# A change to a kernel

A Trainium2 kernel in raw Bass. Each change is traced through the code before it is run; then its result is given, and at the end why.

## The kernel

This version passes the check below. Parts that the changes do not touch are left out, as marked.

~~~python
import numpy as np
import concourse.bass as bass
from concourse import mybir
from contextlib import ExitStack
B, T, C, H = 16, 128, 128, 16
D = C // H
CTX = 96
XH = 64
# ... lines 9 to 14 stand in the diff
LN_EPS = 1e-5
COS_EPS = 1e-8
NORM_FLOOR = 1e-30
# ... lines 18 to 23 stand in the diff
def need(eng, sem, value):
    if isinstance(value, int) and value <= 0:
        return
# ... lines 27 to 33 stand in the diff
            return ctx.enter_context(nc.sbuf_tensor(name, shape, dt))
# ... lines 35 to 41 stand in the diff
        ident_r = sb("ident_r", [128, 128], F32R)
# ... lines 43 to 46 left out
        ones = sb("ones", [128, 128])
        sum_halves = sb("sum_halves", [128, 128])
        minus_half = sb("minus_half", [128, GB, 2])
        ln_eps = sb("ln_eps", [128, GB])
# ... lines 51 to 56 left out
        w_out0 = sb("w_out0", [128, C])
        bo0 = sb("bo0", [128, C])
# ... lines 59 to 65 stand in the diff
        btx = sb("btx", [128, 1])
        wqx = sb("wqx", [128, C])
# ... lines 68 to 72 left out
        bv1 = sb("bv1", [128, C])
# ... lines 74 to 88 stand in the diff
        cs = sb("cs", [128, 2, CTX])
        xT = sb("xT", [128, 2, 128])
        cT = sb("cT", [CTX, 2, 128])
        qg = sb("qg", [128, 2, UN, 128])
# ... lines 93 to 97 left out
        probs = sb("probs", [128, 4, HU, 128])
# ... lines 99 to 105 left out
        xb = sb("xb", [128, 2, C])
        y = sb("y", [128, 2, C])
        st = sb("st", [128, 2, 6])
        mv = sb("mv", [128, 2, 2])
        ve = sb("ve", [128, 2, 1])
        rs = sb("rs", [128, 2, 1])
        xgT = qg[:].rearrange("p h b c -> p h (b c)")
# ... lines 113 to 119 stand in the diff
        cosw = w1_raw[:, 5120:6144].rearrange("p (h b c) -> p h b c", h=2, b=GB)
        nrm = sb("nrm", [128, 2, GB, 2])
        rn = sb("rn", [128, 2, GB, 2])
        gst = sb("gst", [128, 2, GB, 6])
        gmv = sb("gmv", [128, 2, GB, 2])
        gve = sb("gve", [128, 2, GB])
        grs = sb("grs", [128, 2, GB])
        in_hi = sb("in_hi", [128, B * 128], F32R)
        in_lo = sb("in_lo", [128, B * 128], F32R)
# ... lines 129 to 131 left out
        left, hot, coef1, coef2 = (choice[:, k] for k in range(4))
        sm = sb("sm", [128, B])
        sm2 = sb("sm2", [128, B])
        g1 = sb("g1", [128, B])
# ... lines 136 to 138 left out
        cpT = w1_raw[:, 4096:4608].rearrange("p (b c) -> p b c", b=GB)
# ... lines 140 to 145 stand in the diff
        s_w1 = sem("s_w1")
# ... lines 147 to 159 stand in the diff
        FRONT = 16 * (len(front_sp) + len(front_act))
        first_sp = [(causal[:], a["causal"]), (bv0[:], rows(a["L0_attn_b_qkv"][2 * C:3 * C])),
                    (w_out0[:], a["L0_attn_w_out"])]
        first_act = [(sel[:], a["sel"]), (bq0[:], column(a["L0_attn_b_qkv"][0:C])),
                     (bk0[:], column(a["L0_attn_b_qkv"][C:2 * C])), (bo0[:], rows(a["L0_attn_b_out"]))]
# ... lines 165 to 173 stand in the diff
                   (raw[0:2 * E0, 6, :], a["L0_ffn_b1"].rearrange("e (k h) -> (e k) h", k=2)),
                   (raw[0:2 * E1, 7, :], a["L1_ffn_b1"].rearrange("e (k h) -> (e k) h", k=2)),
                   (ctx_all[:].rearrange("p (b c) -> p b c", b=B), a["ctx_768"].rearrange("b p c -> p b c")),
# ... lines 177 to 191 stand in the diff
            def __init__(self, wq, wk, wv, wo, bq, bk, bv, bo, causal, cross):
                self.wq, self.wk, self.wv, self.wo, self.bq = wq, wk, wv, wo, bq
                self.bk, self.bv, self.bo, self.causal, self.cross = bk, bv, bo, causal, cross
        class Attention:
            def __init__(self, name, layers, before):
# ... lines 197 to 250 left out
        class Round:
            def __init__(self, name, gates, first, w2, b1, b2, coef, kind):
# ... lines 253 to 265 left out
                self.boost_lo = sem(name + "_boost_lo") if kind == "boost" else None
                self.boostTs = sem(name + "_boostTs") if kind == "boost" else None
                self.tail = sem(name + "_tail") if kind != "boost" else None
                self.mv = sem(name + "_mv") if kind != "boost" else None
# ... lines 270 to 275 stand in the diff
        boosting = Round("r0", gates0, 0, w2_0, b1_0, b2_0, coef1, "boost")
        fusing = Round("r1", gates0, 0, w2_0, b1_0, b2_0, coef2, "fuse")
        later = Attention("a1", [Layer(wT[:, 2, :], wT[:, 3, :], wT[:, 4, :], wT[:, 5, :],
# ... lines 279 to 286 stand in the diff
            for l in range(len(p.layers)):
# ... lines 288 to 290 left out
                last = l + 1 == len(p.layers)
# ... lines 292 to 299 left out
        def groups(eng, step):
            step(0)
            with eng.Fori(1, NG, 1) as i:
                step(i)
# ... lines 304 to 391 left out
        TURNED = ((XH, C), (XH, CTX), (C, C), (C, C), (C, C), (C, C), (2 * E0, 128), (2 * E1, 128))
        def turned(k):
            rows, cols = TURNED[k]
            return bank[k // 4][0:cols, (k % 4) * 128:(k % 4) * 128 + rows]
        def turn_weights(pe):
            pe.wait_ge(s_late, LATE)
            pe.wait_ge(first.exp, UN * B)
            for k, (rows, cols) in enumerate(TURNED):
                last = nc.tensor.transpose(turned(k), raw[0:rows, k, 0:cols], ident[0:rows, 0:rows])
# ... lines 401 to 408 stand in the diff
        def attention_act(act, p):
            if p.before:
                act.wait_ge(*p.before)
            def step(i, par, l):
# ... lines 413 to 460 left out
        def attention_dve(dve, p, tail=None):
# ... lines 462 to 464 left out
            def step(i, par, l):
                n = 1 - par
                for g in range(UN):
# ... lines 468 to 482 left out
                    if g == 0 and real(i - 2, p.n):
# ... lines 484 to 487 left out
                        nc.vector.reduce_sum(heads, parts.rearrange("p h k d -> p h d k"), AX).then_inc(p.o_norm, 1)
                        dve.wait_ge(p.o_norm, 2 * i - 3)
                        nc.vector.tensor_tensor(heads, heads, rden[:, par, :].unsqueeze(2).broadcast_to([128, H, D]),
                                                ALU.mult).then_inc(p.o_norm, 1)
# ... lines 492 to 498 stand in the diff
                        dve.wait_ge(p.qkv, i + 2)
# ... lines 500 to 503 left out
                    if g == 2 and real(i + 1, p.n):
                        layer, _ = place(p, i + 1, l)
# ... lines 506 to 528 left out
        def attention_pool(pool, p, norms=None):
            if p.before:
                pool.wait_ge(*p.before)
            def step(i, par, l):
# ... lines 533 to 536 left out
                if real(i + 2, p.n):
                    layer, b = place(p, i + 2, l)
                    if layer is not p.layers[0]:
                        pool.wait_ge(p.x, i + 3 - B)
# ... lines 541 to 549 stand in the diff
                                            ALU.subtract).then_inc(s_split, 1)
# ... lines 551 to 557 stand in the diff
                    need(pool, p.pv, 4 * i)
                    for side in range(2):
                        ins = nc.gpsimd.tensor_tensor(padded(1 - par, side, 0), by_side(v_f32[:, 1 - par, :], side),
# ... lines 561 to 576 left out
                if norms and isinstance(i, int) and i == 3:
                    pool.wait_ge(fusing.x, NG)
            sequences(pool, p, step)
# ... lines 580 to 586 stand in the diff
                for h in range(2):
                    pe.wait_ge(x, n if i + h >= 2 else n - B + GB * (i + h + 1))
# ... lines 589 to 591 left out
                    for b in range(GB):
                        last = nc.tensor.transpose(bank[4 * h + 1][0:CTX, cols(b)],
# ... lines 594 to 663 left out
            def weights(i):
                for h in range(2):
                    act.wait_ge(p.R, i + h + 1)
                    for b in range(GB):
                        ins = nc.scalar.activation(cosw[:, h, b, :], bank[4 * h + 2][:, cols(b)], ACT.Copy,
                                                   scale=rn[:, h, b, 0:1])
                    ins.then_inc(p.weights, 1)
            def keep(i):
                for h in range(2):
                    act.wait_ge(p.T1, i + h + 1)
                    need(act, p.logits, i + h - 1)
                    need(act, p.low, i + h - 1)
                    nc.scalar.activation(x1T[:, h, :], bank[4 * h + 3][:], ACT.Copy).then_inc(p.x1T, 1)
                for h in range(2):
                    nc.scalar.activation(in_hi[:, bass.ts(i + h, GB * 128)], bank[4 * h + 3][:],
                                         ACT.Copy).then_inc(p.kept, 1)
# ... lines 680 to 827 left out
                def up(e):
                    k = i * n + e
                    need(pe, p.h, 2 * (k - 1))
                    group = bass.ts(i, GB * 128)
                    for c in range(2):
                        at = (p.first + e) * FH + c * 128
                        dst = bank[2 * (e % 2) + c][:]
                        nc.tensor.matmul(dst, w1_hi[:, at:at + 128], in_hi[:, group], start=True, stop=False)
                        nc.tensor.matmul(dst, w1_lo[:, at:at + 128], in_hi[:, group], start=False, stop=False)
                        nc.tensor.matmul(dst, w1_hi[:, at:at + 128], in_lo[:, group],
                                         start=False, stop=True).then_inc(p.up, 1)
                def down(e):
                    k = i * n + e
                    pe.wait_ge(p.h, 2 * (k + 1))
                    need(pe, p.acc, k - 1)
                    for b in range(GB):
                        for c in range(2):
                            last = nc.tensor.matmul(bank[4 + e % 2][:, cols(b)], hid[:, e % 2, c, cols(b)],
                                                    p.w2[:, e, c, :], start=(c == 0), stop=(c == 1))
                    last.then_inc(p.down, 1)
# ... lines 848 to 901 left out
        def experts_dve(dve, p):
# ... lines 903 to 913 left out
            def normalise(dst, src, m):
                dve.wait_ge(p.rstd, 2 * m)
                for b in range(GB):
                    ins = nc.vector.tensor_scalar(dst[:, b, :], src[:, b, :], gmv[:, 0, b, 0:1],
                                                  grs[:, 0, b:b + 1], ALU.subtract, ALU.mult)
                return ins
# ... lines 920 to 926 stand in the diff
                        nc.vector.scalar_tensor_tensor(
                            total[:], eo_all[:, bass.ts(i, GB * C)].rearrange("p (a b) -> p a b", a=GB), 0.5, kept,
                            ALU.mult, ALU.add).then_inc(p.boost, 1)
# ... lines 930 to 999 left out
        def experts_pool(pool, p):
# ... lines 1001 to 1018 left out
            def step(i):
                need(pool, p.cT, i)
                flat = p.coef[:].rearrange("p a b -> p (a b)")[:, bass.ts(i, GB * E1)]
                nc.gpsimd.tensor_copy(cpad[:, :, 0:n],
                                      flat.rearrange("p (a b) -> p a b", a=GB)[:, :, 0:n]).then_inc(p.padded, 1)
                if real(i - 1, NG):
                    norms(i - 1)
                    if p.kind == "boost":
                        low_boosted(i - 1)
                elif p.kind == "fuse":
                    low_boosted(NG - 1)
                else:
                    pool.wait_ge(p.gates.chain, p.gates.chained[1])
            groups(pool, step)
# ... lines 1033 to 1038 stand in the diff
            for dst, src in front_sp:
                sp.dma_start(dst, src).then_inc(s_front, 16)
            for dst, src in first_sp:
                sp.dma_start(dst, src).then_inc(s_first, 16)
            for dst, src in tokens_sp:
                sp.dma_start(dst, src).then_inc(s_tokens, 16)
# ... lines 1045 to 1055 stand in the diff
            attention_pe(pe, first)
            pe.wait_ge(s_wT, 1)
            gates_pe(pe, gates0)
# ... lines 1059 to 1066 stand in the diff
                act.dma_start(dst, src).then_inc(s_front, 16)
            for dst, src in first_act:
                act.dma_start(dst, src).then_inc(s_first, 16)
            for dst, src in w1_act:
                act.dma_start(dst, src).then_inc(s_w1, 16)
            attention_act(act, first)
            gates_act(act, gates0)
# ... lines 1074 to 1089 stand in the diff
            nc.vector.memset(cpad[:], 0.0)
# ... lines 1091 to 1104 left out
            nc.vector.memset(sm2[:], 0.0).then_inc(s_const, 1)
            attention_dve(dve, first)
            dve.wait_ge(s_late, LATE)
# ... lines 1108 to 1115 stand in the diff
            attention_pool(pool, first)
            pool.wait_ge(s_late, LATE)
# ... lines 1118 to 1130 stand in the diff
    h = p // D
# ... lines 1132 to 1134 left out
    return {
        "ident": np.eye(128, dtype=np.float32),
        "causal": np.where(p[:, None] >= p[None, :], 0.0, -BIG).astype(np.float32),
# ... lines 1138 to 1143 stand in the diff
    from concourse.bass_utils import run_bass_kernel_spmd as _run
    nc = _bacc.Bacc("TRN2", target_bir_lowering=False, num_devices=1)
    arrays, aps = {}, {}
    given = {name: np.ascontiguousarray(inputs[name]) for name in _INS}
    for name, v in {**given, **constants()}.items():
# ... lines 1149 to 1154 stand in the diff
~~~

## The check

Each version is built for the chip and then run in the instruction-level simulator with its race detector on. The run must end, and the outputs must be finite and agree with the reference within bounds. A version can fail by a data race, a semaphore race, a deadlock, NaN or inf, wrong values, a read of memory that it has not written, or a refusal by the build. The simulator fills memory that was never written with NaN and refuses most reads of bytes that still belong to an earlier tile.

## Change 1, to the kernel above

~~~diff
--- before.py
+++ after.py
@@ -9,6 +9,13 @@
 FH = 256
 E0, E1 = 8, 16
 GB = 4
+XS = 132
+TOP = 3
+SLOT = 128
+NT = B * TOP + E1 - 1
+QUADS = (NT + 3) // 4
+PACK = 2 * FH + 2 + C
+ROUND = 8388608.0
 NG = B // GB
 HU = 4
 UN = H // HU
@@ -18,6 +25,8 @@
 BIG = 1e30
 F32 = mybir.dt.float32
 F32R = mybir.dt.float32r
+BF16 = mybir.dt.bfloat16
+I32 = mybir.dt.int32
 ALU = mybir.AluOpType
 ACT = mybir.ActivationFunctionType
 AX = mybir.AxisListType.X
@@ -27,7 +36,7 @@
     eng.wait_ge(sem, value)
 def real(b, n):
     return not isinstance(b, int) or 0 <= b < n
-def decoder(nc, a, out):
+def decoder(nc, a, out, slot_x, slot_y):
     ctx = ExitStack()
     with ctx:
         def sb(name, shape, dt=F32):
@@ -35,7 +44,7 @@
         def sem(name):
             return ctx.enter_context(nc.semaphore(name))
         bank = [ctx.enter_context(nc.psum_tensor(f"bank{n}", [128, 512], F32)) for n in range(8)]
-        x_all = sb("x_all", [128, B * C])
+        x_all = sb("x_all", [128, B * XS])
         ctx_all = sb("ctx_all", [128, B * CTX])
         ident = sb("ident", [128, 128])
         causal = sb("causal", [128, 128])
@@ -59,7 +68,6 @@
         raw = sb("raw", [128, 8, 128])
         wT = sb("wT", [128, 8, 128])
         b1_0 = wT[:, 6, 0:2 * E0]
-        b1_1 = wT[:, 7, 0:2 * E1]
         wv_cos = sb("wv_cos", [128, 128])
         wt_cos = sb("wt_cos", [CTX, 128])
         bvx = sb("bvx", [128, 1])
@@ -74,15 +82,14 @@
         bo1 = sb("bo1", [128, C])
         gate_w0 = sb("gate_w0", [128, 128])
         gate_b0 = sb("gate_b0", [128, E0])
-        gate_w1 = sb("gate_w1", [128, 128])
+        gate_w1 = sb("gate_w1", [128, E1])
         gamma = sb("gamma", [128, C])
         beta = sb("beta", [128, C])
-        w1_hi = sb("w1_hi", [128, (E0 + E1) * FH], F32R)
-        w1_lo = sb("w1_lo", [128, (E0 + E1) * FH], F32R)
+        w1_parts = sb("w1_parts", [128, 2 * E0 * FH], F32R)
+        w1_hi, w1_lo = (w1_parts[:, k * E0 * FH:(k + 1) * E0 * FH] for k in range(2))
         w2_0 = sb("w2_0", [128, E0, 2, C])
-        w2_1 = sb("w2_1", [128, E1, 2, C])
+        pack = sb("pack", [128, E1, PACK])
         b2_0 = sb("b2_0", [128, C])
-        b2_1 = sb("b2_1", [128, C])
         rank0 = sb("rank0", [128, E0])
         rank1 = sb("rank1", [128, E1])
         xs = sb("xs", [128, 2, C])
@@ -113,7 +120,7 @@
         x1T = sb("x1T", [128, 2, GB * 128])
         cgT = kj[0:CTX].rearrange("p h b c -> p h (b c)")
         yg = sb("yg", [128, 2, GB, C])
-        w1_raw = sb("w1_raw", [128, (E0 + E1) * FH])
+        w1_raw = sb("w1_raw", [128, 6144])
         cosine_T = w1_raw[:, 0:4096].rearrange("p (k h c) -> p k h c", k=4, h=2)
         vT, tT, sq = (cosine_T[:, k] for k in range(3))
         diag = w1_raw[:, 4096:5120].rearrange("p (h b c) -> p h b c", h=2, b=GB)
@@ -140,6 +147,51 @@
         total = w1_raw[:, 2560:3072].rearrange("p (b c) -> p b c", b=GB)
         norm1 = raw[:, 0:4, :]
         xo = raw[:, 4:8, :]
+        x_pay = x_all[:].rearrange("p (b c) -> p b c", b=B)[:, :, C:XS]
+        tokens3 = sb("tokens3", [128, B])
+        earlier = sb("earlier", [128, 128], BF16)
+        ones_bf = sb("ones_bf", [128, 128], BF16)
+        earlier_f = sb("earlier_f", [128, 128])
+        tri_e = sb("tri_e", [128, E1 * E1])
+        slot_id = sb("slot_id", [128, 4 * QUADS])
+        tile_at = sb("tile_at", [128, 4 * QUADS])
+        picked = sb("picked", [128, TOP, (B + 1) * E1], BF16)
+        at_most = sb("at_most", [128, TOP, B])
+        left_a = w1_raw[:, 0:256].rearrange("p (b e) -> p b e", e=E1)
+        left_b = w1_raw[:, 256:512].rearrange("p (b e) -> p b e", e=E1)
+        keyed = w1_raw[:, 512:768].rearrange("p (b e) -> p b e", e=E1)
+        soft = w1_raw[:, 768:1024].rearrange("p (b e) -> p b e", e=E1)
+        placed_at = w1_raw[:, 1024:1280].rearrange("p (b e) -> p b e", e=E1)
+        placed_by = w1_raw[:, 1280:2048].rearrange("p (k b e) -> p k b e", k=TOP, e=E1)
+        reach = w1_raw[:, 2048:3072].rearrange("p (t e) -> p t e", e=E1)
+        tri_by = w1_raw[:, 3072:3328].rearrange("p (o e) -> p o e", e=E1)
+        best_rank = sb("best_rank", [128, B])
+        tiles_of = sb("tiles_of", [128, E1])
+        starts = sb("starts", [128, E1])
+        ends = sb("ends", [128, E1])
+        slot_f = sb("slot_f", [128, TOP, B])
+        slot_i = sb("slot_i", [128, TOP, B], I32)
+        owner_f = sb("owner_f", [128, 4 * QUADS])
+        owner_i = sb("owner_i", [128, 4 * QUADS], I32)
+        peak = sb("peak", [128, TOP, B])
+        gate = sb("gate", [128, TOP, B])
+        soft_sum = sb("soft_sum", [128, B])
+        soft_rec = sb("soft_rec", [128, B])
+        keptT = in_hi[:].bitcast(F32)
+        xq = w2_0[:].rearrange("p e k c -> p (e k c)")[:, 0:12 * XS].rearrange("p (n j c) -> p n j c", n=3, j=4)
+        xqT = x1T[:].rearrange("p h (b c) -> p h b c", b=4)
+        flat = probs[:].rearrange("p a b c -> p (a b c)")
+        wq_buf = flat[:, 0:4 * (FH + 2)].rearrange("p (n c) -> p n c", n=4)
+        hidT = flat[:, 4 * (FH + 2):4 * (FH + 2) + 4 * SLOT].rearrange("p (n c s) -> p n c s", n=2, c=2)
+        eo = qg[:, 0]
+        eq_a = sb("eq_a", [128, 4])
+        eq_b = sb("eq_b", [128, 4])
+        row_i = sb("row_i", [128, 2, 4], I32)
+        yt = w1_parts[:].bitcast(F32)[:, 0:2 * GB * TOP * C].rearrange("p (n b k c) -> p n b k c", n=2, b=GB, k=TOP)
+        zt = in_lo[:].bitcast(F32)[:, 0:2 * GB * C].rearrange("p (n b c) -> p n b c", n=2, b=GB)
+        tt = in_lo[:].bitcast(F32)[:, 2 * GB * C:4 * GB * C].rearrange("p (n b c) -> p n b c", n=2, b=GB)
+        shift = sb("shift", [128, 2, GB])
+        zo = raw[:].rearrange("p (h b) c -> p h b c", h=2)
         s_front = sem("s_front")
         s_first = sem("s_first")
         s_tokens = sem("s_tokens")
@@ -147,13 +199,15 @@
         s_split = sem("s_split")
         s_late = sem("s_late")
         s_const = sem("s_const")
+        s_pack = sem("s_pack")
+        s_fill = sem("s_fill")
         s_rawT = sem("s_rawT")
         s_wT = sem("s_wT")
         def column(v):
             return v.rearrange("(c o) -> c o", o=1)
         def rows(v):
             return v.partition_broadcast(128)
-        x_view = x_all[:].rearrange("p (b c) -> p b c", b=B)
+        x_view = x_all[:].rearrange("p (b c) -> p b c", b=B)[:, :, 0:C]
         x_rows = a["x"].rearrange("b p c -> p b c")
         front_sp = [(x_view[:, 0:GB], x_rows[:, 0:GB]), (ident[:], a["ident"])]
         front_act = [(w_qkv[:], a["L0_attn_w_qkv"])]
@@ -165,9 +219,8 @@
         FIRST = 16 * (len(first_sp) + len(first_act))
         tokens_sp = [(x_view[:, g:g + GB], x_rows[:, g:g + GB]) for g in range(GB, B, GB)]
         TOKENS = 16 * len(tokens_sp)
-        w1_view = w1_raw[:].rearrange("p (e h) -> p e h", e=E0 + E1)
-        w1_act = [(w1_view[:, 0:E0], a["L0_ffn_W1"].rearrange("e c h -> c e h")),
-                  (w1_view[:, E0:E0 + E1], a["L1_ffn_W1"].rearrange("e c h -> c e h"))]
+        w1_view = w1_raw[:, 0:E0 * FH].rearrange("p (e h) -> p e h", e=E0)
+        w1_act = [(w1_view, a["L0_ffn_W1"].rearrange("e c h -> c e h"))]
         late_sp = [(raw[0:XH, 0, :], a["L0_xattn_Wv"]), (raw[0:XH, 1, 0:CTX], a["L0_xattn_Wt"]),
                    (raw[:, 2, :], a["L1_attn_Wq"]), (raw[:, 3, :], a["L1_attn_Wk"]),
                    (raw[:, 4, :], a["L1_attn_Wv"]), (raw[:, 5, :], a["L1_attn_Wo"]),
@@ -177,15 +230,25 @@
                    (bvx[0:XH], column(a["L0_xattn_bv"])),
                    (btx[0:XH], column(a["L0_xattn_bt"])), (btx[XH:128], column(a["L0_xattn_bt"])),
                    (gate_w0[:, 0:E0], a["L0_ffn_gate_W"]), (gate_b0[:], rows(a["L0_ffn_gate_b"])),
-                   (rank0[:], rows(a["rank0"])), (gate_w1[:, 0:E1], a["L1_ffn_gate"]), (rank1[:], rows(a["rank1"])),
-                   (b2_0[0:E0, :], a["L0_ffn_b2"]), (b2_1[0:E1, :], a["L1_ffn_b2"]),
+                   (rank0[:], rows(a["rank0"])), (gate_w1[:], a["L1_ffn_gate"]), (rank1[:], rows(a["rank1"])),
+                   (b2_0[0:E0, :], a["L0_ffn_b2"]),
                    (gamma[:], rows(a["L0_ffn_ln_gamma"])), (beta[:], rows(a["L0_ffn_ln_beta"])),
                    (wqx[:], a["L1_xattn_wq"]), (wkx[:], a["L1_xattn_wk"]),
                    (wvx[:], a["L1_xattn_wv"]), (wox[:], a["L1_xattn_wo"]),
                    (bq1[:], column(a["L1_xattn_bq"])), (bk1[:], column(a["L1_xattn_bk"])),
                    (bv1[:], rows(a["L1_xattn_bv"])), (bo1[:], rows(a["L1_xattn_bo"])),
                    (w2_0[:], a["L0_ffn_W2"].rearrange("e (k h) c -> h e k c", k=2)),
-                   (w2_1[:], a["L1_ffn_W2"].rearrange("e (k h) c -> h e k c", k=2))]
+                   (earlier_f[:], a["before"]), (tri_e[:], rows(a["tri_e"])),
+                   (slot_id[:], a["slot_id"]), (tile_at[:], rows(a["tile_at"])),
+                   (tokens3[:], a["tokens3"])]
+        pack_sp = [(pack[:, :, 0:FH], a["L1_ffn_W1"].rearrange("e c h -> c e h")),
+                   (pack[:, :, FH:FH + C], a["L1_ffn_W2"][:, 0:128].rearrange("e h c -> h e c")),
+                   (pack[:, :, FH + C:2 * FH], a["L1_ffn_W2"][:, 128:256].rearrange("e h c -> h e c")),
+                   (pack[:, :, 2 * FH + 2:PACK], rows(a["L1_ffn_b2"]))]
+        PACKED = 16 * len(pack_sp)
+        fills_sp = [(slot_x.rearrange("(t p) c -> t p c", p=SLOT),
+                     a["empty"].rearrange("(o p) c -> o p c", o=1).broadcast_to([4 * QUADS, SLOT, XS]))]
+        FILLED = 16 * len(fills_sp)
         LATE = 16 * len(late_sp)
         CONSTS = 14
         class Layer:
@@ -270,6 +333,41 @@
                 self.rstd = sem(name + "_rstd") if kind != "boost" else None
                 self.x = sem(name + "_x") if kind != "boost" else None
                 self.out = sem(name + "_out") if kind == "mix" else None
+        class Sparse:
+            def __init__(self, name, before):
+                self.x, self.n, self.y = before.x, before.n, before.y
+                for_ = name + "_"
+                self.turned = sem(for_ + "turned")
+                self.kept = sem(for_ + "kept")
+                self.logits = sem(for_ + "logits")
+                self.chain = sem(for_ + "chain")
+                self.left = sem(for_ + "left")
+                self.picked = sem(for_ + "picked")
+                self.soft = sem(for_ + "soft")
+                self.prefix = sem(for_ + "prefix")
+                self.placed = sem(for_ + "placed")
+                self.owners = sem(for_ + "owners")
+                self.gated = sem(for_ + "gated")
+                self.sent = sem(for_ + "sent")
+                self.quad = [sem(for_ + f"quad{k}") for k in range(3)]
+                self.quadT = sem(for_ + "quadT")
+                self.quadTs = sem(for_ + "quadTs")
+                self.row = sem(for_ + "row")
+                self.w = sem(for_ + "w")
+                self.up = sem(for_ + "up")
+                self.h = sem(for_ + "h")
+                self.down = sem(for_ + "down")
+                self.eo = sem(for_ + "eo")
+                self.back = [sem(for_ + f"back{k}") for k in range(4)]
+                self.rows = [sem(for_ + f"rows{k}") for k in range(2)]
+                self.z = sem(for_ + "z")
+                self.zx = sem(for_ + "zx")
+                self.sum = sem(for_ + "sum")
+                self.mv = sem(for_ + "mv")
+                self.rstd = sem(for_ + "rstd")
+                self.done = sem(for_ + "done")
+                self.out = [sem(for_ + f"out{k}") for k in range(2)]
+                self.links = 0
         first = Attention("a0", [Layer(w_qkv[:, 0:C], w_qkv[:, C:2 * C], w_qkv[:, 2 * C:3 * C], w_out0[:],
                                        bq0, bk0, bv0, bo0, True, False)], None)
         gates0 = Gates("g0", E0, gate_w0, gate_b0, rank0, True, first)
@@ -279,8 +377,7 @@
                                        zero_col, zero_col, zero_row, zero_row, True, False),
                                  Layer(wqx[:], wkx[:], wvx[:], wox[:], bq1, bk1, bv1, bo1, False, True)],
                           (fusing.total, NG))
-        gates1 = Gates("g1", E1, gate_w1, None, rank1, False, later)
-        mixing = Round("r2", gates1, E0, w2_1, b1_1, b2_1, coef1, "mix")
+        routed = Sparse("s1", later)
         def sequences(eng, p, step):
             for i in range(-2, 4):
                 step(i, i % 2, 0)
@@ -401,8 +498,12 @@
             last.then_inc(s_rawT, 1)
         def keep_weights(act):
             act.wait_ge(s_rawT, 1)
-            for k, (rows, cols) in enumerate(TURNED):
+            for k, (rows, cols) in reversed(list(enumerate(TURNED))):
                 places = {0: [wv_cos[:, 0:XH]], 1: [wt_cos[:, 0:XH], wt_cos[:, XH:128]]}
+                if k == 7:
+                    nc.scalar.activation(pack[:, :, 2 * FH:2 * FH + 2],
+                                         turned(k).rearrange("p (e c) -> p e c", c=2), ACT.Copy)
+                    continue
                 for dst in places.get(k, [wT[0:cols, k, 0:rows]]):
                     last = nc.scalar.activation(dst, turned(k), ACT.Copy)
             last.then_inc(s_wT, 1)
@@ -492,7 +593,7 @@
                     if g == 1 and real(i - 3, p.n):
                         dve.wait_ge(p.rstd, 2 * i - 4)
                         _, b = place(p, i - 3, l)
-                        nc.vector.tensor_scalar(x_all[:, bass.ts(b, C)], y[:, n, :], mv[:, n, 0:1],
+                        nc.vector.tensor_scalar(x_all[:, bass.ds(b * XS, C)], y[:, n, :], mv[:, n, 0:1],
                                                 rs[:, n, :], ALU.subtract, ALU.mult).then_inc(p.x, 1)
                     if g == 1 and real(i + 1, p.n):
                         layer, _ = place(p, i + 1, l)
@@ -541,9 +642,9 @@
                     need(pool, p.turned, i + 1)
                     if layer.cross:
                         nc.gpsimd.tensor_copy(cs[:, par, :], ctx_all[:, bass.ts(b, CTX)])
-                    nc.gpsimd.tensor_copy(xs[:, par, :], x_all[:, bass.ts(b, C)]).then_inc(p.copied, 1)
+                    nc.gpsimd.tensor_copy(xs[:, par, :], x_all[:, bass.ds(b * XS, C)]).then_inc(p.copied, 1)
                 if p is first and real(i, p.n):
-                    part = bass.ts(i, (E0 + E1) * FH // B)
+                    part = bass.ts(i, E0 * FH // B)
                     nc.gpsimd.tensor_copy(w1_hi[:, part], w1_raw[:, part]).then_inc(s_split, 1)
                     pool.wait_ge(s_split, 2 * i + 1)
                     nc.gpsimd.tensor_tensor(w1_lo[:, part], w1_raw[:, part], w1_hi[:, part],
@@ -551,7 +652,7 @@
                 if real(i - 2, p.n):
                     need(pool, p.y, i - 3)
                     layer, b = place(p, i - 2, l)
-                    nc.gpsimd.tensor_tensor(xb[:, par, :], x_all[:, bass.ts(b, C)], layer.bo[:],
+                    nc.gpsimd.tensor_tensor(xb[:, par, :], x_all[:, bass.ds(b * XS, C)], layer.bo[:],
                                             ALU.add).then_inc(p.res, 1)
                 if real(i + 1, p.n):
                     pool.wait_ge(p.v, i + 2)
@@ -580,7 +681,7 @@
         def cols(b):
             return slice(b * 128, (b + 1) * 128)
         def tokens(i):
-            return x_all[:, bass.ts(i, GB * C)].rearrange("p (a b) -> p a b", a=GB)
+            return x_all[:, bass.ds(i * (GB * XS), GB * XS)].rearrange("p (a b) -> p a b", a=GB)[:, :, 0:C]
         def gates_pe(pe, p):
             x, n = p.before
             def front(i):
@@ -920,7 +1021,7 @@
             def every(t):
                 return t[:].unsqueeze(1).broadcast_to([128, GB, C])
             def tail(i, part):
-                kept = x_all[:, bass.ts(i, GB * C)].rearrange("p (a b) -> p a b", a=GB)
+                kept = x_all[:, bass.ds(i * (GB * XS), GB * XS)].rearrange("p (a b) -> p a b", a=GB)[:, :, 0:C]
                 if p.kind == "boost":
                     if part == 0:
                         need(dve, p.boostT, i)
@@ -1033,6 +1134,294 @@
             if p.kind == "fuse":
                 return norms
             norms(NG - 1)
+        def quad_tiles(q):
+            return range(4 * q, min(4 * q + 4, NT))
+        def route_pe(pe, p):
+            for i in range(NG):
+                pe.wait_ge(p.x, p.n - B + GB * (i + 1))
+                for b in range(GB):
+                    last = nc.tensor.transpose(bank[i][:, cols(b)], tokens(i)[:, b, :], ident[:])
+                last.then_inc(p.turned, 1)
+            for i in range(NG):
+                pe.wait_ge(p.kept, i + 1)
+                for b in range(GB):
+                    at = (GB * i + b) * E1
+                    last = nc.tensor.matmul(bank[4][:, at:at + E1], keptT[:, bass.ts(GB * i + b, 128)], gate_w1[:],
+                                            start=True, stop=True)
+                last.then_inc(p.logits, 1)
+            for k in range(TOP):
+                pe.wait_ge(p.picked, k + 1)
+                nc.tensor.matmul(bank[5][:, 0:(B + 1) * E1], earlier[:], picked[:, k, :], start=(k == 0), stop=False)
+                for d in range(1, B + 1):
+                    last = nc.tensor.matmul(bank[5][:, d * E1:(B + 1) * E1], ones_bf[:],
+                                            picked[:, k, 0:(B + 1 - d) * E1], start=False,
+                                            stop=(k == TOP - 1 and d == B))
+                last.then_inc(p.prefix, 1)
+        def route_act(act, p):
+            for i in range(NG):
+                act.wait_ge(p.turned, i + 1)
+                nc.scalar.activation(keptT[:, bass.ts(i, GB * 128)], bank[i][:], ACT.Copy).then_inc(p.kept, 1)
+            act.wait_ge(p.left, 2)
+            nc.scalar.activation(soft[:], left_a[:], ACT.Exp).then_inc(p.soft, 1)
+            act.wait_ge(p.picked, TOP)
+            nc.scalar.activation(gate[:], peak[:], ACT.Exp).then_inc(p.soft, 1)
+        def route_dve(dve, p):
+            def chained(ins):
+                p.links += 1
+                ins.then_inc(p.chain, 1)
+                dve.wait_ge(p.chain, p.links)
+            def each(t):
+                return t.unsqueeze(2).broadcast_to([128, B, E1])
+            nc.vector.tensor_copy(x_pay[:, :, 0], tokens3[:])
+            nc.vector.memset(x_pay[:, :, 3], 0.0)
+            nc.vector.tensor_copy(earlier[:], earlier_f[:]).then_inc(p.left, 1)
+            dve.wait_ge(p.logits, NG)
+            ranks = rank1[:].unsqueeze(1).broadcast_to([128, B, E1])
+            logits = bank[4][:, 0:B * E1].rearrange("p (b e) -> p b e", e=E1)
+            chained(nc.vector.reduce_max(best_rank[:], logits, AX))
+            nc.vector.tensor_tensor(left_a, logits, each(best_rank[:]), ALU.subtract).then_inc(p.left, 1)
+            dve.wait_ge(p.left, 2)
+            left = left_a
+            for k in range(TOP):
+                hot = picked[:, k, 0:B * E1].rearrange("p (b e) -> p b e", e=E1)
+                if k == 0:
+                    chained(nc.vector.scalar_tensor_tensor(keyed, left, 0.0, ranks, ALU.is_equal, ALU.mult))
+                else:
+                    chained(nc.vector.reduce_max(peak[:, k, :], left, AX))
+                    chained(nc.vector.tensor_tensor(keyed, left, each(peak[:, k, :]), ALU.is_equal))
+                    chained(nc.vector.tensor_tensor(keyed, keyed, ranks, ALU.mult))
+                chained(nc.vector.reduce_max(best_rank[:], keyed, AX))
+                nc.vector.tensor_tensor(hot, keyed, each(best_rank[:]), ALU.is_equal).then_inc(p.picked, 1)
+                dve.wait_ge(p.picked, k + 1)
+                if k + 1 < TOP:
+                    chained(nc.vector.scalar_tensor_tensor(left_b, hot, -BIG, left, ALU.mult, ALU.add))
+                    left = left_b
+            dve.wait_ge(p.prefix, TOP)
+            ahead = bank[5][:, 0:B * E1].rearrange("p (b e) -> p b e", e=E1)
+            chained(nc.vector.tensor_scalar(tiles_of[:], bank[5][:, B * E1:(B + 1) * E1], SLOT / 2 - 0.5, 1.0 / SLOT,
+                                            ALU.add, ALU.mult))
+            chained(nc.vector.tensor_scalar(tiles_of[:], tiles_of[:], ROUND, ROUND, ALU.add, ALU.subtract))
+            chained(nc.vector.tensor_tensor(tri_by, tri_e[:].rearrange("p (o e) -> p o e", e=E1),
+                                            tiles_of[:].unsqueeze(1).broadcast_to([128, E1, E1]), ALU.mult))
+            chained(nc.vector.reduce_sum(starts[:], tri_by, AX))
+            chained(nc.vector.tensor_tensor(placed_at, ahead, starts[:].unsqueeze(1).broadcast_to([128, B, E1]),
+                                            ALU.add))
+            every = picked[:, :, 0:B * E1].rearrange("p k (b e) -> p k b e", e=E1)
+            for k in range(TOP):
+                chained(nc.vector.tensor_tensor(placed_by[:, k], every[:, k], placed_at, ALU.mult))
+            chained(nc.vector.reduce_sum(slot_f[:].rearrange("p k b -> p (k b)"),
+                                         placed_by.rearrange("p k b e -> p (k b) e"), AX))
+            nc.vector.tensor_copy(x_pay[:, :, 1], slot_f[:, 0, :]).then_inc(p.placed, 1)
+            nc.vector.tensor_copy(x_pay[:, :, 2], slot_f[:, 2, :]).then_inc(p.placed, 1)
+            nc.vector.tensor_copy(slot_i[:], slot_f[:]).then_inc(p.placed, 1)
+            chained(nc.vector.scalar_tensor_tensor(ends[:], tiles_of[:], float(SLOT), starts[:], ALU.mult, ALU.add))
+            chained(nc.vector.tensor_tensor(reach[0:1], tile_at[0:1, :].unsqueeze(2).broadcast_to([1, 4 * QUADS, E1]),
+                                            ends[0:1, :].unsqueeze(1).broadcast_to([1, 4 * QUADS, E1]), ALU.is_ge))
+            chained(nc.vector.reduce_sum(owner_f[0:1, :], reach[0:1], AX))
+            nc.vector.tensor_scalar(owner_i[0:1, :], owner_f[0:1, :], float(E1 - 1), float(PACK),
+                                    ALU.min, ALU.mult).then_inc(p.owners, 1)
+            dve.wait_ge(p.soft, 2)
+            chained(nc.vector.reduce_sum(soft_sum[:], soft, AX))
+            chained(nc.vector.reciprocal(soft_rec[:], soft_sum[:]))
+            chained(nc.vector.tensor_tensor(gate[:], gate[:], soft_rec[:].unsqueeze(1).broadcast_to([128, TOP, B]),
+                                            ALU.mult))
+            chained(nc.vector.reduce_sum(soft_sum[:], gate[:].rearrange("p k b -> p b k"), AX))
+            chained(nc.vector.tensor_scalar(soft_sum[:], soft_sum[:], 1e-12, None, ALU.max))
+            chained(nc.vector.reciprocal(soft_rec[:], soft_sum[:]))
+            nc.vector.tensor_tensor(gate[:], gate[:], soft_rec[:].unsqueeze(1).broadcast_to([128, TOP, B]),
+                                    ALU.mult).then_inc(p.gated, 1)
+        def owners(kind, q):
+            _, at = nc.values_load_multi_w_load_instructions(owner_i[0:1, 4 * q:4 * q + 4], engines=[kind],
+                                                             min_val=0, max_val=(E1 - 1) * PACK)
+            return at
+        packed = pack[:].rearrange("p e c -> p (e c)")
+        def tiles_pe(pe, p):
+            pe.wait_ge(s_pack, PACKED)
+            pe.wait_ge(p.owners, 1)
+            def turn_quad(q):
+                pe.wait_ge(p.quad[q % 3], 16 * (q // 3 + 1))
+                need(pe, p.quadTs, q - 1)
+                for j in range(4):
+                    last = nc.tensor.transpose(bank[q % 2][:, cols(j)], xq[:, q % 3, j, 0:C], ident[:])
+                last.then_inc(p.quadT, 1)
+            def up(t):
+                pe.wait_ge(p.w, t + 1)
+                need(pe, p.h, t - 1)
+                for c in range(2):
+                    last = nc.tensor.matmul(bank[2 + t % 2][:, cols(c)], wq_buf[:, t % 4, cols(c)],
+                                            xqT[:, t // 4 % 2, t % 4, :], start=True, stop=True)
+                last.then_inc(p.up, 1)
+            def down(t, at):
+                pe.wait_ge(p.h, t + 1)
+                need(pe, p.eo, t - 1)
+                for c in range(2):
+                    last = nc.tensor.matmul(bank[4 + t % 2][:, 0:C], hidT[:, t % 2, c, :],
+                                            packed[:, bass.ds(at + (FH + c * C), C)], start=(c == 0), stop=(c == 1))
+                last.then_inc(p.down, 1)
+            turn_quad(0)
+            last = None
+            for q in range(QUADS):
+                at = owners(mybir.EngineType.PE, q)
+                for t in quad_tiles(q):
+                    if t % 4 == 0:
+                        pe.wait_ge(p.quadTs, q + 1)
+                    up(t)
+                    if t % 4 == 1 and q + 1 < QUADS:
+                        turn_quad(q + 1)
+                    if t > 0:
+                        down(t - 1, last)
+                    last = at[t % 4]
+            down(NT - 1, last)
+        def tiles_act(act, p):
+            def keep_quad(q):
+                act.wait_ge(p.quadT, q + 1)
+                need(act, p.up, 4 * (q - 1))
+                nc.scalar.activation(xqT[:, q % 2].rearrange("p a b -> p (a b)"), bank[q % 2][:],
+                                     ACT.Copy).then_inc(p.quadTs, 1)
+            keep_quad(0)
+            for q in range(QUADS):
+                for t in quad_tiles(q):
+                    act.wait_ge(p.up, t + 1)
+                    need(act, p.down, t - 1)
+                    for c in range(2):
+                        ins = nc.scalar.activation(hidT[:, t % 2, c, :], bank[2 + t % 2][:, cols(c)], ACT.Relu,
+                                                   bias=wq_buf[:, t % 4, FH + c:FH + c + 1])
+                    ins.then_inc(p.h, 1)
+                    if t % 4 == 2 and q + 1 < QUADS:
+                        keep_quad(q + 1)
+        def tiles_dve(dve, p):
+            dve.wait_ge(p.owners, 1)
+            dve.wait_ge(s_pack, PACKED)
+            place = {}
+            def weights(t):
+                if t % 4 == 0:
+                    for j, at in enumerate(owners(mybir.EngineType.DVE, t // 4)):
+                        place[t + j] = at
+                need(dve, p.h, t - 3)
+                nc.vector.tensor_copy(wq_buf[:, t % 4, 0:FH], packed[:, bass.ds(place[t], FH)])
+                nc.vector.tensor_copy(wq_buf[:, t % 4, FH:FH + 2],
+                                      packed[:, bass.ds(place[t] + 2 * FH, 2)]).then_inc(p.w, 1)
+            def rows_of(q):
+                dve.wait_ge(p.quad[q % 3], 16 * (q // 3 + 1))
+                need(dve, p.back[3], 16 * (q - 1))
+                here = slot_id[:, 4 * q:4 * q + 4]
+                nc.vector.tensor_tensor(eq_a[:], xq[:, q % 3, :, C + 1], here, ALU.is_equal).then_inc(p.row, 1)
+                nc.vector.tensor_tensor(eq_b[:], xq[:, q % 3, :, C + 2], here, ALU.is_equal).then_inc(p.row, 1)
+                dve.wait_ge(p.row, 4 * q + 2)
+                nc.vector.tensor_tensor(eq_b[:], eq_b[:], eq_a[:], ALU.subtract).then_inc(p.row, 1)
+                dve.wait_ge(p.row, 4 * q + 3)
+                nc.vector.tensor_tensor(row_i[:, q % 2, :], xq[:, q % 3, :, C], eq_b[:], ALU.add).then_inc(p.row, 1)
+            def keep(t):
+                dve.wait_ge(p.down, t + 1)
+                need(dve, p.back[t % 4], 16 * (t // 4))
+                nc.vector.tensor_tensor(eo[:, t % 4, :], bank[4 + t % 2][:, 0:C],
+                                        packed[:, bass.ds(place[t] + (2 * FH + 2), C)], ALU.add).then_inc(p.eo, 1)
+            weights(0)
+            weights(1)
+            rows_of(0)
+            for t in range(NT):
+                if t + 2 < NT:
+                    weights(t + 2)
+                keep(t)
+                if t % 4 == 2 and t // 4 + 1 < QUADS:
+                    rows_of(t // 4 + 1)
+        def sparse_pool(pool, p):
+            pool.wait_ge(s_fill, FILLED)
+            pool.wait_ge(p.placed, TOP)
+            for k in range(TOP):
+                for b in range(B):
+                    nc.gpsimd.indirect_dma_start(slot_x, bass.IndirectOffsetOnAxis(ap=slot_i[:, k, b:b + 1], axis=0),
+                                                 x_all[:, bass.ts(b, XS)], None).then_inc(p.sent, 16)
+            for t in range(NT):
+                if t % 4 == 0:
+                    pool.wait_ge(p.row, 4 * (t // 4 + 1))
+                pool.wait_ge(p.eo, t + 1)
+                nc.gpsimd.indirect_dma_start(slot_y,
+                                             bass.IndirectOffsetOnAxis(ap=row_i[:, t // 4 % 2, t % 4:t % 4 + 1], axis=0),
+                                             eo[:, t % 4, :], None).then_inc(p.back[t % 4], 16)
+            for i in range(NG):
+                pool.wait_ge(p.z, i + 1)
+                nc.gpsimd.tensor_tensor(zt[:, i % 2], zt[:, i % 2], tokens(i), ALU.add).then_inc(p.zx, 1)
+                if i > 0:
+                    deviations(pool, p, i - 1)
+            deviations(pool, p, NG - 1)
+        def deviations(pool, p, i):
+            pool.wait_ge(p.mv, i + 1)
+            nc.gpsimd.tensor_tensor(gve[:, i % 2, :], gmv[:, i % 2, :, 1], ln_eps[:], ALU.add).then_inc(p.rstd, 1)
+            pool.wait_ge(p.rstd, 3 * i + 1)
+            nc.gpsimd.tensor_tensor(grs[:, i % 2, :], gve[:, i % 2, :], minus_half[:, :, 0], ALU.pow).then_inc(p.rstd, 1)
+            pool.wait_ge(p.rstd, 3 * i + 2)
+            nc.gpsimd.scalar_tensor_tensor(shift[:, i % 2, :], gmv[:, i % 2, :, 0], -1.0, grs[:, i % 2, :],
+                                           ALU.mult, ALU.mult).then_inc(p.rstd, 1)
+        def combine_act(act, p):
+            act.wait_ge(p.gated, 1)
+            def scale(i):
+                act.wait_ge(p.rows[i % 2], 16 * (i // 2 + 1))
+                need(act, p.sum, 2 * (i - 1))
+                for b in range(GB):
+                    ins = nc.scalar.activation(zt[:, i % 2, b, :], yt[:, i % 2, b, 1, :], ACT.Copy,
+                                               scale=gate[:, 1, GB * i + b:GB * i + b + 1])
+                ins.then_inc(p.z, 1)
+            def normal(i):
+                act.wait_ge(p.rstd, 3 * (i + 1))
+                need(act, p.out[i % 2], 16 * (i // 2))
+                for b in range(GB):
+                    ins = nc.scalar.activation(zo[:, i % 2, b, :], tt[:, i % 2, b, :], ACT.Identity,
+                                               bias=shift[:, i % 2, b:b + 1], scale=grs[:, i % 2, b:b + 1])
+                ins.then_inc(p.done, 1)
+            for i in range(NG):
+                scale(i)
+                if i > 0:
+                    normal(i - 1)
+            normal(NG - 1)
+        def combine_dve(dve, p):
+            def sums(i):
+                dve.wait_ge(p.rows[i % 2], 16 * (i // 2 + 1))
+                dve.wait_ge(p.zx, i + 1)
+                need(dve, p.done, i - 1)
+                for b in range(GB):
+                    ins = nc.vector.scalar_tensor_tensor(tt[:, i % 2, b, :], yt[:, i % 2, b, 0, :],
+                                                         gate[:, 0, GB * i + b:GB * i + b + 1], zt[:, i % 2, b, :],
+                                                         ALU.mult, ALU.add)
+                ins.then_inc(p.sum, 1)
+                dve.wait_ge(p.sum, 2 * i + 1)
+                for b in range(GB):
+                    ins = nc.vector.scalar_tensor_tensor(tt[:, i % 2, b, :], yt[:, i % 2, b, 2, :],
+                                                         gate[:, 2, GB * i + b:GB * i + b + 1], tt[:, i % 2, b, :],
+                                                         ALU.mult, ALU.add)
+                ins.then_inc(p.sum, 1)
+                dve.wait_ge(p.sum, 2 * i + 2)
+                for b in range(GB):
+                    nc.vector.bn_stats(gst[:, i % 2, b, :], tt[:, i % 2, b, :])
+                dve.drain()
+                for b in range(GB):
+                    ins = nc.vector.bn_aggr(gmv[:, i % 2, b, :], gst[:, i % 2, b, :])
+                ins.then_inc(p.mv, 1)
+            for i in range(NG):
+                sums(i)
+        def sparse_sp(sp, p):
+            sp.wait_ge(p.sent, 16 * TOP * B)
+            rows_x = slot_x.rearrange("(q j s) c -> q s j c", j=4, s=SLOT)
+            for q in range(QUADS):
+                need(sp, p.quadT, q - 2)
+                need(sp, p.row, 4 * (q - 2))
+                sp.dma_start(xq[:, q % 3], rows_x[q]).then_inc(p.quad[q % 3], 16)
+            for k in range(4):
+                sp.wait_ge(p.back[k], 16 * ((NT - k + 3) // 4))
+            rows_y = slot_y[0:TOP * B * T, :].rearrange("(b t k) c -> t b (k c)", b=B, k=TOP)
+            for i in range(NG):
+                need(sp, p.sum, 2 * (i - 1))
+                need(sp, p.z, i - 1)
+                sp.dma_start(yt[:, i % 2].rearrange("p b k c -> p b (k c)"), rows_y[:, GB * i:GB * (i + 1), :]
+                             ).then_inc(p.rows[i % 2], 16)
+                if i > 0:
+                    stored(sp, p, i - 1)
+            stored(sp, p, NG - 1)
+            for k in range(2):
+                sp.wait_ge(p.out[k], 16 * NG // 2)
+        def stored(sp, p, i):
+            sp.wait_ge(p.done, i + 1)
+            sp.dma_start(out[bass.ts(i, GB), :, :].rearrange("b p c -> p b c"), zo[:, i % 2]).then_inc(p.out[i % 2], 16)
         block = ctx.enter_context(nc.Block())
         @block.sync
         def _(sp):
@@ -1045,11 +1434,11 @@
             sp.wait_ge(s_const, 4)
             for dst, src in late_sp:
                 sp.dma_start(dst, src).then_inc(s_late, 16)
-            def step(i):
-                sp.wait_ge(mixing.x, i + 1)
-                sp.dma_start(out[bass.ts(i, GB), :, :].rearrange("b p c -> p b c"), xo[:]).then_inc(mixing.out, 16)
-            groups(sp, step)
-            sp.wait_ge(mixing.out, 16 * NG)
+            for dst, src in pack_sp:
+                sp.dma_start(dst, src).then_inc(s_pack, 16)
+            for dst, src in fills_sp:
+                sp.dma_start(dst, src).then_inc(s_fill, 16)
+            sparse_sp(sp, routed)
         @block.tensor
         def _(pe):
             pe.wait_ge(s_front, FRONT)
@@ -1059,8 +1448,8 @@
             experts_pe(pe, boosting)
             experts_pe(pe, fusing)
             attention_pe(pe, later)
-            gates_pe(pe, gates1)
-            experts_pe(pe, mixing)
+            route_pe(pe, routed)
+            tiles_pe(pe, routed)
         @block.scalar
         def _(act):
             for dst, src in front_act:
@@ -1074,16 +1463,18 @@
             experts_act(act, boosting)
             experts_act(act, fusing)
             attention_act(act, later)
-            gates_act(act, gates1)
-            experts_act(act, mixing)
+            route_act(act, routed)
+            tiles_act(act, routed)
+            combine_act(act, routed)
         @block.vector
         def _(dve):
             nc.vector.memset(b2_0[:], 0.0).then_inc(s_const, 1)
-            nc.vector.memset(b2_1[:], 0.0).then_inc(s_const, 1)
+            nc.vector.memset(picked[:], 0.0).then_inc(s_const, 1)
             nc.vector.memset(gate_w0[:], 0.0).then_inc(s_const, 1)
-            nc.vector.memset(gate_w1[:], 0.0).then_inc(s_const, 1)
+            nc.vector.memset(peak[:], 0.0).then_inc(s_const, 1)
             nc.vector.memset(v_pad[:].rearrange("p a b c -> p (a b c)").bitcast(F32), 0.0).then_inc(s_const, 1)
             nc.vector.memset(ones[:], 1.0)
+            nc.vector.memset(ones_bf[:], 1.0)
             nc.vector.memset(minus_half[:], -0.5)
             nc.vector.memset(zero_col[:], 0.0)
             nc.vector.memset(zero_row[:], 0.0)
@@ -1108,8 +1499,9 @@
             gates_dve(dve, gates0)
             experts_dve(dve, boosting)
             attention_dve(dve, later, experts_dve(dve, fusing))
-            gates_dve(dve, gates1)
-            experts_dve(dve, mixing)
+            route_dve(dve, routed)
+            tiles_dve(dve, routed)
+            combine_dve(dve, routed)
         @block.gpsimd
         def _(pool):
             pool.wait_ge(s_front, FRONT)
@@ -1118,13 +1510,17 @@
             gates_pool(pool, gates0)
             experts_pool(pool, boosting)
             attention_pool(pool, later, experts_pool(pool, fusing))
-            gates_pool(pool, gates1)
-            experts_pool(pool, mixing)
+            sparse_pool(pool, routed)
 _INS = ['x', 'ctx_768', 'L0_attn_w_qkv', 'L0_attn_b_qkv', 'L0_attn_w_out', 'L0_attn_b_out', 'L0_xattn_Wv',
         'L0_xattn_bv', 'L0_xattn_Wt', 'L0_xattn_bt', 'L0_ffn_gate_W', 'L0_ffn_gate_b', 'L0_ffn_W1', 'L0_ffn_b1',
         'L0_ffn_W2', 'L0_ffn_b2', 'L0_ffn_ln_gamma', 'L0_ffn_ln_beta', 'L1_attn_Wq', 'L1_attn_Wk', 'L1_attn_Wv',
         'L1_attn_Wo', 'L1_xattn_wq', 'L1_xattn_bq', 'L1_xattn_wk', 'L1_xattn_bk', 'L1_xattn_wv', 'L1_xattn_bv',
         'L1_xattn_wo', 'L1_xattn_bo', 'L1_ffn_gate', 'L1_ffn_W1', 'L1_ffn_b1', 'L1_ffn_W2', 'L1_ffn_b2']
+def empty_rows():
+    row = np.zeros((SLOT, XS), np.float32)
+    row[:, C] = TOP * B * T + np.arange(SLOT)
+    row[:, C + 1:C + 3] = -1.0
+    return row
 def constants():
     p = np.arange(128)
     sel = np.zeros((128, 2, UN), np.float32)
@@ -1138,6 +1534,12 @@
         "sel": sel,
         "rank0": np.arange(E0, 0, -1).astype(np.float32),
         "rank1": np.arange(E1, 0, -1).astype(np.float32),
+        "before": (p[:, None] < p[None, :]).astype(np.float32),
+        "tri_e": (SLOT * np.tril(np.ones((E1, E1)), -1)).astype(np.float32).reshape(-1),
+        "slot_id": (p[:, None] + SLOT * np.arange(4 * QUADS)[None, :]).astype(np.float32),
+        "tile_at": (SLOT * np.arange(4 * QUADS)).astype(np.float32),
+        "tokens3": (TOP * (p[:, None] + T * np.arange(B)[None, :]) + 1).astype(np.float32),
+        "empty": empty_rows(),
     }
 def kernel(**inputs):
     import concourse.bacc as _bacc
@@ -1149,6 +1551,8 @@
         arrays[f"in_{name}"] = v
         aps[name] = nc.dram_tensor(f"in_{name}", v.shape, mybir.dt.from_np(v.dtype), kind="ExternalInput").ap()
     out = nc.dram_tensor("out_0", (B, T, C), F32, kind="ExternalOutput").ap()
-    decoder(nc, aps, out)
+    slot_x = nc.dram_tensor("slot_x", (4 * QUADS * SLOT, XS), F32, kind="Internal").ap()
+    slot_y = nc.dram_tensor("slot_y", (TOP * B * T + SLOT, C), F32, kind="Internal").ap()
+    decoder(nc, aps, out, slot_x, slot_y)
     r = _run(nc, [arrays], core_ids=[0])
     return r.results[0]["out_0"]
~~~

### Trace

1. The hunks in order.
- Constants: XS=132, TOP=3, SLOT=128, NT=63, QUADS=16, PACK=642; types BF16 and I32.
- `x_all` becomes [128, 16*132], with payload columns 128..131 per token row. `gate_w1` shrinks; `w1_hi`/`w1_lo` become halves of `w1_parts`; `w2_1` and `b2_1` go, and `pack` [128,16,642] arrives.
- Aliases: routing scratch in `w1_raw` 0..3328, `keptT` on `in_hi`, `xq` on `w2_0`, `xqT` on `x1T`, `wq_buf`/`hidT` on `probs`, `eo` on `qg`, `yt` on `w1_parts`, `zt`/`tt` on `in_lo`, `zo` on `raw`.
- DMAs: `w1_act` 2 to 1; `late_sp` changes; `pack_sp` (4) and `fills_sp` (1) are new.
- Class `Sparse` replaces gates1 and mixing; `keep_weights` is reversed, with k=7 going into `pack`.
- x indices use stride XS; the split uses 128 columns per step.
- New route, tiles and combine functions, Pool scatters and SP loads; memsets of `picked`, `peak` and `ones_bf`; DRAM tensors `slot_x` and `slot_y`.

2. Space. `pack` adds 41,088 bytes. The w1 pair falls from 49,152 to 16,384 and `w2_1` frees 16,384. New small buffers are about 6 KiB, so the sum stays about level. Alias sizes: `xq` 1584 of 2048, `hidT` ends at 1544 of 2048, `yt` 3072 of 4096, `reach` 64*16=1024. All fit.

3. Constants count. The five early memsets still each increment `s_const`, and `sp.wait_ge(s_const, 4)` covers `b2_0` and `gate_w0` before their late DMAs. `CONSTS = 14` holds. The Pool wait on `s_w1` is left out; whether it follows `len(w1_act)` cannot be read.

4. Does `s_wT` still cover all copies in `keep_weights`? Reversed, k=7 comes first and k=0 last, so `last.then_inc(s_wT, 1)` sits on the final ACT instruction, and ACT is strict FIFO. Columns 512..513 of `pack` touch none of the four DMA ranges 0:256, 256:384, 384:512 and 514:642. `tiles_dve` reads them long after PE has waited on `s_wT`.

5. Route PE. Bank i is written when `p.x` reaches `p.n - B + GB*(i+1)`; the last group waits for all tokens. The banks of the attention tail are left out, so bank 2 with four tokens possibly pending cannot be judged. Logits enter bank 4 after `kept` for each group, and the last transpose needs the final x. `in_hi` was last read in the fuse round.

6. Prefix. k=0, `start=True`, writes bank 5 columns 0..271. Later matmuls have start False on subsets, so they add. d=16 puts block 0 into block 16, which accumulates totals. The final block of `picked` is zero from the memset. `earlier[p,m]` is 1 for p<m, giving counts ahead. The PE wait on `picked` follows the DVE write of `earlier` in DVE order.

7. Tile arithmetic. (count+63.5)/128 rounded: 0 gives 0, 1 gives 1, 128 gives 1, 129 gives 2. Total tiles are at most 48+15=63=NT. `starts` sums 128*tiles for e<o. Owners clamp at 15, so the offset is at most 9630, and 9630+514+128=10272 is exactly the row length of `pack`. All chained DVE results are waited on by `p.chain` before use.

8. Picks. `left_a` has maximum 0; `keyed` selects by rank; `left_b` masks by -1e30. `peak[:,0]` is 0 from its memset, so exp gives 1. ACT waits for `picked` 3. The gate is normalised after `p.soft` 2.

9. Row decoding. The payload is 3*token+1; an equal slot 0 subtracts one, an equal slot 2 adds one. So k=0,1,2 give 3t, 3t+1, 3t+2. Empty rows hold 6144+s with -1 flags and land in the spare `slot_y` rows.

10. Quad loop. SP for q=3 needs `quadT` 1 and `row` 4, freeing `xq[0]`; q=15 needs 13 and 52. PE turns quad q+1 at t%4==1; ACT keeps it at t%4==2 after `up` 4q. `up(t)` needs h of t-2, bank 2+t%2; `down(t)` needs eo of t-2. `weights(t)` needs h of t-4. No cycle appears; `weights(t+2)` precedes `keep(t)`, so PE always has w for t+1.

11. Can `row_i[q%2]` be overwritten while an older scatter reads it? `rows_of(q)` waits only for `back[3]`. It runs after `keep` of tiles 4(q-1) to 4(q-1)+2, which waited for `back[0..2]` at 16*(q-1). All four are covered.

12. Combine. `rows[i%2]` reaches 16*(i//2+1); `yt` reuse waits for sum 2(i-1) and z i-1; `tt` reuse waits for `done` i-1, which also covers gmv, grs and shift. At i=3 SP holds sum 4 and z 2. `16 * NG // 2` is 32, two stores per slot. `back` totals are 16,16,16,15, matching 63 tiles.

13. First scatter to `slot_x`. Pool waits for `s_fill` and three `placed`. The 48 scatters write distinct slots, because every token-expert pair has its own slot. SP reads only after 768, the full total.

14. Second scatter to `slot_y`. Real rows 3t+k are unique. What of the empty ones? `empty_rows` gives `TOP * B * T + np.arange(SLOT)`, and `broadcast_to([4 * QUADS, SLOT, XS])` repeats these same 128 numbers for every tile. Within one DMA they are unique. Across tiles they are not: slot s unfilled in tile t and in tile t+1 both target row 6144+s.

15. What orders those two writes? `pool.wait_ge(p.eo, t + 1)` waits for DVE, not for the previous DMA. `need(dve, p.back[t % 4], 16 * (t // 4))` only orders tile t after tile t-4. So t to t+3 may all be in flight, each on its own semaphore. The Trainium skill's DMA page says two DMAs through the same engine or queue are not ordered, and that only the completion semaphore gives order.

16. Does the overlap occur? 6144 picks over 16 experts use 48 tiles plus partials. Tiles past the last used one are wholly empty: with about 56 used, tiles 56..62 each write all rows 6144..6271. Avoiding adjacent empty tiles would require 62 or 63 used tiles. The overlap is nearly certain for ordinary inputs.

17. Does any read notice? `slot_y[0:TOP * B * T, :]` leaves the spare rows out, so values are unharmed. The conflict is write against write only. Whether the detector resolves indirect rows, or treats Pool's one queue as ordered, is not stated.

18. Weighing. Arithmetic, reuse waits and the loop order close. Left-out lines keep small risks at `s_w1` and bank 2. The one fault the printed lines show is the unordered repeated writing of the spare `slot_y` rows from `sparse_pool`. The forecast is a data race in DRAM, with a substantial chance of passing if the detector does not count those garbage rows.

Verdict before the run: it fails with a data race (chance of passing: 47 in 100).

### Result

The version was refused by the build.

~~~text
ValueError: I-12991: Engine Pool is invalid for TensorScalarPtr instruction. Must be DVE. A scalar_tensor_tensor runs only on the Vector engine (DVE), and the compiler refuses the program. Use nc.vector.scalar_tensor_tensor
  line 1505, in decoder: @block.gpsimd
  line 1513, in _: sparse_pool(pool, routed)
  line 1346, in sparse_pool: deviations(pool, p, i - 1)
  line 1354, in deviations: nc.gpsimd.scalar_tensor_tensor(shift[:, i % 2, :], gmv[:, i % 2, :, 0], -1.0, grs[:, i % 2, :],
~~~

## Trying a fix

Steps 12 and 18 passed the combine stage without asking whether Pool may run each instruction. The message names line 1354, the `nc.gpsimd.scalar_tensor_tensor` that change 1 added in `deviations`, reached from line 1346 in `sparse_pool`. It lowers to TensorScalarPtr, which Pool may not execute, so the build stops before anything runs. The operation forms `shift` as minus mean times `grs`, the bias of `normal`. A repair has to supply that sign and product on an engine that accepts them. Moving it to DVE would need a new wait inside `sums`. Pool already runs `tensor_tensor`, and `peak[:, 0, :]` holds zeros: it is memset and the loop writes `peak` only for k of 1 and 2. Zero minus mean, then times `grs`, gives the same value with four increments a group. No other printed Pool line uses this instruction.

~~~diff
--- before.py
+++ after.py
@@ -1348,10 +1348,12 @@
         def deviations(pool, p, i):
             pool.wait_ge(p.mv, i + 1)
+            nc.gpsimd.tensor_tensor(shift[:, i % 2, :], peak[:, 0, 0:GB], gmv[:, i % 2, :, 0],
+                                    ALU.subtract).then_inc(p.rstd, 1)
             nc.gpsimd.tensor_tensor(gve[:, i % 2, :], gmv[:, i % 2, :, 1], ln_eps[:], ALU.add).then_inc(p.rstd, 1)
-            pool.wait_ge(p.rstd, 3 * i + 1)
+            pool.wait_ge(p.rstd, 4 * i + 2)
             nc.gpsimd.tensor_tensor(grs[:, i % 2, :], gve[:, i % 2, :], minus_half[:, :, 0], ALU.pow).then_inc(p.rstd, 1)
-            pool.wait_ge(p.rstd, 3 * i + 2)
-            nc.gpsimd.scalar_tensor_tensor(shift[:, i % 2, :], gmv[:, i % 2, :, 0], -1.0, grs[:, i % 2, :],
-                                           ALU.mult, ALU.mult).then_inc(p.rstd, 1)
+            pool.wait_ge(p.rstd, 4 * i + 3)
+            nc.gpsimd.tensor_tensor(shift[:, i % 2, :], shift[:, i % 2, :], grs[:, i % 2, :],
+                                    ALU.mult).then_inc(p.rstd, 1)
         def combine_act(act, p):
             act.wait_ge(p.gated, 1)
@@ -1364,5 +1366,5 @@
                 ins.then_inc(p.z, 1)
             def normal(i):
-                act.wait_ge(p.rstd, 3 * (i + 1))
+                act.wait_ge(p.rstd, 4 * (i + 1))
                 need(act, p.out[i % 2], 16 * (i // 2))
                 for b in range(GB):
~~~

Only `tensor_tensor` remains in `deviations`, so the refusal should go. The counts agree: Pool waits for 4i+2 and 4i+3, and ACT for 4(i+1). The early write of `shift` follows `p.mv`, which follows `done` of the group two before, so its last reader has finished. No space is added. The version has not yet run, so the repeated spare rows of `slot_y` or a fault in left-out lines may show now; that keeps the chance near even. Chance of passing: 56 in 100.

The patched version was refused by the build.

~~~text
DOES NOT COMPILE: [INTERNAL_ERROR] [NCC_INLA001] Unhandled exception with message: === BIR verification failed ===
Reason: Instruction output is consumed by FP32r matmult I-991 but is not rounded to FP32r
Instruction: I-6768
Opcode: Activation
Instruction Source: (Activation: I-6768)Source Kernel "kernel:"File "kernel.py",line 1163
Output index: 0
Argument AP:
Access Pattern: [[2048,128],[1,512]]
Offset: 0
Memory Location: {in_hi}@SB<0,200864>(128x8192)#Internal DebugInfo: <in_hi||[128, 2048]>
~~~

### A second try, on top of the first

The first fault is gone; another that it hid now shows. The verifier finds output of Activation I-6768 unrounded in `in_hi`, 512 columns at offset 0, although FP32r matmul I-991 reads that tensor. It fits the first write of `keptT` in `route_act`: change 1 made `keptT` an F32 bitcast of `in_hi`. The matmuls that read `in_hi` run earlier, so being dead does not exempt the bytes. `zt` and `tt` on `in_lo` repeat the slip. Plain F32 space is needed: `w1_raw` has 6144 columns and routing ends at 3328, so `keptT` fits 3328 to 5376. After routing, `yt`, `zt` and `tt` take 5120. The unordered spare rows of steps 14 to 16 are mended too, with distinct rows for all 8192 slots.

~~~diff
--- before.py
+++ after.py
@@ -178,5 +178,5 @@
         soft_sum = sb("soft_sum", [128, B])
         soft_rec = sb("soft_rec", [128, B])
-        keptT = in_hi[:].bitcast(F32)
+        keptT = w1_raw[:, 3328:5376]
         xq = w2_0[:].rearrange("p e k c -> p (e k c)")[:, 0:12 * XS].rearrange("p (n j c) -> p n j c", n=3, j=4)
         xqT = x1T[:].rearrange("p h (b c) -> p h b c", b=4)
@@ -188,7 +188,7 @@
         eq_b = sb("eq_b", [128, 4])
         row_i = sb("row_i", [128, 2, 4], I32)
-        yt = w1_parts[:].bitcast(F32)[:, 0:2 * GB * TOP * C].rearrange("p (n b k c) -> p n b k c", n=2, b=GB, k=TOP)
-        zt = in_lo[:].bitcast(F32)[:, 0:2 * GB * C].rearrange("p (n b c) -> p n b c", n=2, b=GB)
-        tt = in_lo[:].bitcast(F32)[:, 2 * GB * C:4 * GB * C].rearrange("p (n b c) -> p n b c", n=2, b=GB)
+        yt = w1_raw[:, 0:3072].rearrange("p (n b k c) -> p n b k c", n=2, b=GB, k=TOP)
+        zt = w1_raw[:, 3072:4096].rearrange("p (n b c) -> p n b c", n=2, b=GB)
+        tt = w1_raw[:, 4096:5120].rearrange("p (n b c) -> p n b c", n=2, b=GB)
         shift = sb("shift", [128, 2, GB])
         zo = raw[:].rearrange("p (h b) c -> p h b c", h=2)
@@ -248,5 +248,5 @@
         PACKED = 16 * len(pack_sp)
         fills_sp = [(slot_x.rearrange("(t p) c -> t p c", p=SLOT),
-                     a["empty"].rearrange("(o p) c -> o p c", o=1).broadcast_to([4 * QUADS, SLOT, XS]))]
+                     a["empty"].rearrange("(t p) c -> t p c", p=SLOT))]
         FILLED = 16 * len(fills_sp)
         LATE = 16 * len(late_sp)
@@ -1520,6 +1520,6 @@
         'L1_xattn_wo', 'L1_xattn_bo', 'L1_ffn_gate', 'L1_ffn_W1', 'L1_ffn_b1', 'L1_ffn_W2', 'L1_ffn_b2']
 def empty_rows():
-    row = np.zeros((SLOT, XS), np.float32)
-    row[:, C] = TOP * B * T + np.arange(SLOT)
+    row = np.zeros((4 * QUADS * SLOT, XS), np.float32)
+    row[:, C] = TOP * B * T + np.arange(4 * QUADS * SLOT)
     row[:, C + 1:C + 3] = -1.0
     return row
@@ -1555,5 +1555,5 @@
     out = nc.dram_tensor("out_0", (B, T, C), F32, kind="ExternalOutput").ap()
     slot_x = nc.dram_tensor("slot_x", (4 * QUADS * SLOT, XS), F32, kind="Internal").ap()
-    slot_y = nc.dram_tensor("slot_y", (TOP * B * T + SLOT, C), F32, kind="Internal").ap()
+    slot_y = nc.dram_tensor("slot_y", (TOP * B * T + 4 * QUADS * SLOT, C), F32, kind="Internal").ap()
     decoder(nc, aps, out, slot_x, slot_y)
     r = _run(nc, [arrays], core_ids=[0])
~~~

No printed F32 alias on an F32R tensor remains except the older `v_pad` memset, which passed before. SBUF does not grow. `keptT` follows the later attention and ends before DVE passes its wait for `logits`. `yt` follows all `back` totals, hence routing. Every empty slot now has its own row in `slot_y`. The risks are left-out aliases of `w1_raw` and bank 2, and a detector that treats whole scatters as overlapping; nothing past the build has run yet. Chance of passing: 60 in 100.

The patched version passed the check.

The run confirms that both refusals are gone and that the patched version, not run on a chip, passes in the simulator. The patch cures both causes of refusal and adds no wait between engines. Room in `w1_raw` beside left-out lines was an assumption when tried. The spare-row hunk, tested by no run alone, is unproven as a cure for a reported race; it enlarges `empty` to 8192 rows and `slot_y` to 14336.

## Why change 1 failed

Two build rules decide the case, and both come from the messages. A `scalar_tensor_tensor` is legal on the Vector engine alone. A compute result written to memory that FP32r matmuls read, the memset of `v_pad` to 0.0 aside, has to be rounded to FP32r by the instruction that writes it; a `bitcast(F32)` view hides the tensor's type from the writer but not from the verifier, and an earlier last use does not lift the rule.

Before the change, the printed writers of `in_hi` on ACT, and of `w1_hi` and `w1_lo` on Pool, used the tensors under their F32R type, so their results were rounded. The change added plain F32 writes through such views. The message names only the one on `in_hi`; that the verifier would also refuse the views on `in_lo` is inferred, since no run tested them. The older memset of `v_pad` to 0.0 through a `bitcast(F32)` view is in the passing versions too, so the view alone is not what the verifier refuses.

No order of events is involved in either refusal.

On a chip. The build refuses this version, so no program exists and nothing reaches a chip.

The trace in hindsight. Step 12 was the first miss. It treated `shift` only as a buffer that `done` protects from reuse, and never asked which engine writes it. Every other printed `scalar_tensor_tensor` call in the change goes through `nc.vector`, a contrast that called for a check of the engine.

Steps 1 and 2 hold the second miss. They listed `keptT` on `in_hi`, `yt` on `w1_parts` and `zt` and `tt` on `in_lo`, but asked only whether aliases fit by size, not whether plain F32 may be written where FP32r matmuls read.

Steps 14 to 16 found that scatters of neighbouring tiles can write the same spare rows of `slot_y` with no wait for the earlier one to complete. The code and the DMA page support that as a write-against-write overlap, harmless to the outputs by step 17. The refused versions never reached the race detector, and the patched version gives each slot its own row, so no run shows whether the detector would report it. Step 18 was false where it called this the one fault that the printed lines show, and the forecast ranked it without first asking whether the program could be built.

To carry over. Before tracing semaphores, check that each new instruction is legal on its engine and that each new alias keeps the dtype rule of the memory under it: here `scalar_tensor_tensor` is for the Vector engine alone, and a compute result written to memory that FP32r matmuls read, the memset of `v_pad` to 0.0 aside, has to be rounded to FP32r, which a plain F32 view of that memory does not do, even when those matmuls run earlier.
